# A change to a kernel

A Trainium2 kernel in raw Bass. Each change is traced through the code before it is run; then its result is given, and at the end why.

## The kernel

This version passes the check below. Lines that stand in the diff are not repeated here, as marked.

~~~python
from contextlib import ExitStack
import numpy as np
import concourse.bass as bass
from concourse import mybir
P = 128
B, S, D, L, H = 2, 1024, 256, 77, 1024
CHUNK = 512
NC = B * S // CHUNK
CB = S // CHUNK
T = CHUNK // P
KD = D // P
KH = H // P
# ... lines 13 to 18 stand in the diff
W1_SCALE = 2.0 ** -10
# ... lines 20 to 29 stand in the diff
    out_rows = out.rearrange("(c p t) d -> p c t d", c=NC, p=P)
    ctx = ExitStack()
    with ctx:
        def sb(name, shape, dt=f32):
            return ctx.enter_context(nc.sbuf_tensor(name, shape, dt))
        def sem(name):
            return ctx.enter_context(nc.semaphore(name))
# ... lines 37 to 43 stand in the diff
        bfc_sb = sb("bfc_sb", [L, D])
        mask_sb = sb("mask_sb", [P, BL], u8)
        scal = sb("scal", [P, 5])
        k0_sb = sb("k0_sb", [P, 2 * KD, H], u8)
# ... lines 48 to 53 stand in the diff
        ident = sb("ident", [P, P])
        ones = sb("ones", [P, P])
        wq_mean = sb("wq_mean", [P, 2, KD])
        wqc = sb("wqc", [P, KD, D])
        bq_wide = sb("bq_wide", [P, KD, P])
        KT = sb("KT", [P, KD, BL])
        VT = sb("VT", [P, KD, BL])
        G = sb("G", [P, KD, NC, L])
        key_bias = sb("key_bias", [P, NC, L])
        V2 = sb("V2", [L, NC, D])
        gates = sb("gates", [P, 2])
        gate_x = sb("gate_x", [P, NC])
        all_masked = sb("all_masked", [P, 4, B])
        signs = sb("signs", [P, 3, 2])
        weight_scale = sb("weight_scale", [P, 5])
# ... lines 69 to 78 stand in the diff
        neg_max = sb("neg_max", [P, T])
# ... lines 80 to 85 stand in the diff
        h1 = [sb(f"h1_{h}", [P, KH, CHUNK], f16) for h in ("hi", "lo")]
        h2 = [sb(f"h2_{h}", [P, KH, CHUNK], f16) for h in ("hi", "lo")]
        hid = [ctx.enter_context(nc.psum_tensor(f"hid{i}", [P, 512], f32)) for i in range(NF)]
        aux = [ctx.enter_context(nc.psum_tensor(f"aux{i}", [P, 512], f32)) for i in range(4)]
        ps_K, ps_V, ps_G, ps_qb = (h[:, 0:BL * n].rearrange("p (a b) -> p a b", a=n)
# ... lines 91 to 98 stand in the diff
        x_in = [sem(f"x_in{c}") for c in range(NC)]
        xT_in = sem("xT_in")
        k0_in, k1_in, k2_in = sem("k0_in"), [sem(f"k1_in{i}") for i in range(2)], sem("k2_in")
        ident_step = sem("ident_step")
        ones_set = sem("ones_set")
# ... lines 104 to 114 stand in the diff
                                                  sem("nT_lo_done"))
        hidden_mm, hi_done, lo_done = sem("hidden_mm"), sem("hi_done"), sem("lo_done")
# ... lines 117 to 133 stand in the diff
            with sp.Fori(0, NC - 1) as c:
                sp.wait_ge(scores_mm, c + 1)
                sp.dma_start(xT_sb[:], xT[:, bass.ds(c + 1, 1)]).then_inc(xT_in, 16)
                sp.wait_ge(rows_done, T * c + T)
                sp.dma_start(out_rows[:, bass.ds(c, 1)], x_sb[:, bass.ds(c, 1)]).then_inc(stored, 16)
            for t in range(T):
                sp.wait_ge(rows_done, T * (NC - 1) + t + 1)
                sp.dma_start(out_rows[:, NC - 1, t], x_sb[:, NC - 1, t]).then_inc(stored, 16)
# ... lines 142 to 153 stand in the diff
                nc.gpsimd.tensor_scalar(W1[:, k], k1_sb[:, k], weight_scale[:, 2:3], weight_scale[:, 3:4],
                                        ALU.mult, ALU.add).then_inc(W1_done, 1)
            pool.wait_ge(k2_in, 16)
# ... lines 157 to 213 stand in the diff
            mlp(NC - 1, False)
# ... lines 215 to 244 stand in the diff
                for t in range(T):
# ... lines 246 to 298 stand in the diff
                    dve.wait_ge(hi_done, HB * c + n + 1)
                    V.scalar_tensor_tensor(lo[:, n % KH], hid[n % NF][:, :], 0.0, hi[:, n % KH],
# ... lines 301 to 317 stand in the diff
            V.scalar_tensor_tensor(signs[:, 1], scal[:, 2:4], 0.0, signs[:, 0],
                                   ALU.is_gt, ALU.subtract).then_inc(setup_step, 1)
            dve.wait_ge(setup_step, 2)
            V.tensor_scalar(weight_scale[:, 0:1], signs[:, 1, 0:1], 2 * W0_SCALE, None, ALU.mult)
            V.tensor_scalar(weight_scale[:, 1:2], signs[:, 1, 0:1], -2 * W0_SCALE, None, ALU.mult)
# ... lines 323 to 339 stand in the diff
            dve.wait_ge(cols_in, 16)
            dve.wait_ge(ones_set, 1)
# ... lines 342 to 383 stand in the diff
        @block.tensor
        def _(pe):
            def query_scores(c):
                pe.wait_ge(xT_in, 16 * c + 16)
                for t in range(T):
                    for k in range(KD):
                        g = G[:, k, c] if isinstance(c, int) else G[:, k, bass.ds(c, 1)]
                        last = nc.tensor.matmul(ps_scores[:, t], xT_sb[:, k, t * P:(t + 1) * P], g,
                                                start=(k == 0), stop=(k == KD - 1))
# ... lines 393 to 454 stand in the diff
            for m in range(KD):
                for k in range(KD):
                    last = nc.tensor.matmul(ps_K[:, m], wkT_sb[:, k, m * P:(m + 1) * P], ctxT_sb[:, k],
                                            start=(k == 0), stop=(k == KD - 1))
            last.then_inc(kv_mm, 1)
            pe.wait_ge(wqc_done, KD)
            pe.wait_ge(KT_done, KD)
            for m in range(KD):
                for k in range(KD):
                    last = nc.tensor.matmul(ps_G[:, m], wqc[:, k, m * P:(m + 1) * P], KT[:, k],
                                            start=(k == 0), stop=(k == KD - 1))
            last.then_inc(kv_mm, 1)
            pe.wait_ge(bq_wide_done, KD)
# ... lines 468 to 481 stand in the diff
                for k in range(KD):
                    last = nc.tensor.matmul(ps_V2[0:L, b * D:(b + 1) * D], VT[:, k, b * L:(b + 1) * L], wfcT_sb[:, k],
                                            start=(k == 0), stop=(k == KD - 1))
            last.then_inc(kv_mm, 1)
            pe.wait_ge(ident_step, 2)
            transpose_probs(0)
# ... lines 488 to 496 stand in the diff
def kernel(**inputs):
    import concourse.bacc as bacc
    from concourse.bass_utils import run_bass_kernel_spmd
    a = {name: np.asarray(v) for name, v in inputs.items()}
    def tiles(m):
        return np.ascontiguousarray(m.reshape(m.shape[0] // P, P, m.shape[1]).transpose(1, 0, 2))
    x = a["x"].reshape(B * S, D)
    arrays = {
# ... lines 505 to 511 stand in the diff
        "bfc": a["L0_xattn_bfc"],
        "mask": a["mask_BxS2_bk0"].reshape(BL),
        "scalars": np.concatenate([a[n].reshape(1) for n in
                                   ("g_xattn", "g_ffn", "L0_ffn_s0", "L0_ffn_s1", "L0_ffn_s2")]),
        "k0": tiles(a["L0_ffn_k0"]),
        "k1": tiles(a["L0_ffn_k1"]),
        "k2": tiles(a["L0_ffn_k2"]),
    }
    arrays = {n: np.ascontiguousarray(v) for n, v in arrays.items()}
    nc = bacc.Bacc("TRN2", target_bir_lowering=False, num_devices=1)
    args = [nc.dram_tensor(n, v.shape, mybir.dt.from_np(v.dtype), kind="ExternalInput").ap()
            for n, v in arrays.items()]
    out = nc.dram_tensor("out", (B * S, D), mybir.dt.float32, kind="ExternalOutput").ap()
    flamingo_kernel(nc, *args, out)
    r = run_bass_kernel_spmd(nc, [arrays], core_ids=[0])
    return r.results[0]["out"].reshape(B, S, D)
~~~

## The check

Each version is built for the chip and then run in the instruction-level simulator with its race detector on. The run must end, and the outputs must be finite and agree with the reference within bounds. A version can fail by a data race, a semaphore race, a deadlock, NaN or inf, wrong values, a read of memory that it has not written, or a refusal by the build. The simulator fills memory that was never written with NaN and refuses most reads of bytes that still belong to an earlier tile.

## Change 1, to the kernel above

~~~diff
--- before.py
+++ after.py
@@ -13,6 +13,8 @@
 BL = B * L
 HB = 2 * KH
 TB = 512 // D
+HALVES = T // TB
+HALF = CHUNK // HALVES
 NF = 4
 N_SCALE = 2.0 ** 10
 W0_SCALE = 2.0 ** -4
@@ -20,10 +22,9 @@
 OUT_SCALE = 4.0 / (N_SCALE * W0_SCALE * W1_SCALE)
 MASKED = -1e30
 EPS = 1e-5
-RSQRT_GUESS = float(0x5F3759DF)
-LN_STEPS = 3 + 3 * 3
-ATTEND_STEPS = 2 * LN_STEPS + 8
-def flamingo_kernel(nc, x, xT, ctxT, wkT, wq, wfcT, bias_cols, bfc, mask, scalars, k0, k1, k2, out):
+RSTD_STEPS = 5
+ATTEND_STEPS = 2 * (2 + RSTD_STEPS) + HALVES + 3
+def flamingo_kernel(nc, x, xT, ctxT, wkT, wvT, wq, wfcT, bias_cols, bfc, mask, scalars, k0, k1, k2, out):
     f32, f16, u8, i32 = mybir.dt.float32, mybir.dt.float16, mybir.dt.uint8, mybir.dt.int32
     ALU, ACT, AX = mybir.AluOpType, mybir.ActivationFunctionType, mybir.AxisListType
     x_rows = x.rearrange("(c p t) d -> p c t d", c=NC, p=P)
@@ -37,7 +38,8 @@
         x_sb = sb("x_sb", [P, NC, T, D])
         xT_sb = sb("xT_sb", [P, KD, CHUNK])
         ctxT_sb = sb("ctxT_sb", [P, KD, BL])
-        wkT_sb = sb("wkT_sb", [P, KD, 2 * D])
+        wkT_sb = sb("wkT_sb", [P, KD, D])
+        wvT_sb = sb("wvT_sb", [P, KD, D])
         wq_sb = sb("wq_sb", [P, KD, D])
         wfcT_sb = sb("wfcT_sb", [P, KD, D])
         cols = sb("cols", [P, 6])
@@ -48,6 +50,7 @@
         k1_sb = sb("k1_sb", [P, KH, H], u8)
         k2_sb = sb("k2_sb", [P, KH, D], u8)
         W0 = sb("W0", [P, KD, H], f16)
+        W0_top = sb("W0_top", [P, KD, H], f16)
         W0_bottom = sb("W0_bottom", [P, KD, H], f16)
         W1 = sb("W1", [P, KH, H], f16)
         W2 = sb("W2", [P, KH, D], f16)
@@ -69,10 +72,10 @@
         out_gate = sb("out_gate", [P, 3])
         stats = sb("stats", [P, T, 6])
         mean_var = sb("mean_var", [P, T, 2])
-        rs_var = sb("rs_var", [P, T])
-        rs_half = sb("rs_half", [P, T], i32)
-        rs_y = sb("rs_y", [P, 4, T])
-        rs_t = sb("rs_t", [P, 2, T])
+        var_eps = sb("var_eps", [P, T])
+        std = sb("std", [P, T])
+        rstd_guess = sb("rstd_guess", [P, T])
+        newton = sb("newton", [P, 2, T])
         wait_bearer = sb("wait_bearer", [P, 1])
         rstd_q = sb("rstd_q", [P, T])
         scores = sb("scores", [P, T, L])
@@ -80,6 +83,7 @@
         probs = sb("probs", [P, T, L])
         prob_sum = sb("prob_sum", [P, T])
         row_scale = sb("row_scale", [P, 2, T])
+        rstd_n = sb("rstd_n", [P, T])
         probsT = sb("probsT", [L, CHUNK])
         xn = sb("xn", [P, T, D])
         nT = [sb(f"nT_{h}", [P, KD, CHUNK], f16) for h in ("hi", "lo")]
@@ -91,8 +95,8 @@
                                    for h, n in zip(hid, (KD, KD, KD, 1)))
         ps_V2 = aux[2]
         ps_scores = aux[0][:, 0:T * L].rearrange("p (t l) -> p t l", t=T)
-        ps_probsT = aux[1]
-        ps_nT = aux[0:2]
+        ps_probsT = [aux[1], aux[0]]
+        ps_nT = [aux[h][:, :].rearrange("p (k n) -> p k n", k=KD) for h in range(HALVES)]
         ps_rows = [aux[2 + t // TB][:, (t % TB) * D:(t % TB + 1) * D] for t in range(T)]
         ctx_in, wk_in, wv_in, wq_in, wfc_in = sem("ctx_in"), sem("wk_in"), sem("wv_in"), sem("wq_in"), sem("wfc_in")
         cols_in, scal_in, mask_in, bfc_in = sem("cols_in"), sem("scal_in"), sem("mask_in"), sem("bfc_in")
@@ -104,11 +108,13 @@
         setup_step = sem("setup_step")
         wqc_done, bq_wide_done = sem("wqc_done"), sem("bq_wide_done")
         kv_mm = sem("kv_mm")
+        key_bias_done = sem("key_bias_done")
         KT_done, VT_done, G_done, V2_done = sem("KT_done"), sem("VT_done"), sem("G_done"), sem("V2_done")
         gates_done, weight_scale_done = sem("gates_done"), sem("weight_scale_done")
-        W0_bottom_done, W0_done, W1_done, W2_done = (sem("W0_bottom_done"), sem("W0_done"),
+        W0_parts_done, W0_done, W1_done, W2_done = (sem("W0_parts_done"), sem("W0_done"),
                                                      sem("W1_done"), sem("W2_done"))
         attend_step = sem("attend_step")
+        std_done = sem("std_done")
         scores_mm, neg_max_done, probs_done = sem("scores_mm"), sem("neg_max_done"), sem("probs_done")
         probsT_mm, probsT_done, values_mm = sem("probsT_mm"), sem("probsT_done"), sem("values_mm")
         xn_done, nT_mm, nT_hi_done, nT_lo_done = (sem("xn_done"), sem("nT_mm"), sem("nT_hi_done"),
@@ -117,17 +123,21 @@
         rows_mm, rows_done = sem("rows_mm"), sem("rows_done")
         stored = sem("stored")
         block = ctx.enter_context(nc.Block())
+        def at(tensor, c):
+            return tensor[:, c] if isinstance(c, int) else tensor[:, bass.ds(c, 1)]
         @block.sync
         def _(sp):
             sp.dma_start(ctxT_sb[:], ctxT).then_inc(ctx_in, 16)
-            sp.dma_start(wkT_sb[:, :, 0:D], wkT[:, :, 0:D]).then_inc(wk_in, 16)
+            sp.dma_start(wkT_sb[:], wkT).then_inc(wk_in, 16)
+            sp.dma_start(wq_sb[:], wq).then_inc(wq_in, 16)
+            sp.dma_start(x_sb[:, 0], x_rows[:, 0]).then_inc(x_in[0], 16)
             sp.dma_start(xT_sb[:], xT[:, 0]).then_inc(xT_in, 16)
-            sp.dma_start(x_sb[:, 0], x_rows[:, 0]).then_inc(x_in[0], 16)
-            sp.dma_start(wkT_sb[:, :, D:2 * D], wkT[:, :, D:2 * D]).then_inc(wv_in, 16)
+            sp.dma_start(wvT_sb[:], wvT).then_inc(wv_in, 16)
             sp.dma_start(wfcT_sb[:], wfcT).then_inc(wfc_in, 16)
+            sp.dma_start(k0_sb[:], k0).then_inc(k0_in, 16)
             for i in range(2):
-                half = slice(i * KH // 2, (i + 1) * KH // 2)
-                sp.dma_start(k1_sb[:, half], k1[:, half]).then_inc(k1_in[i], 16)
+                part = slice(i * KH // 2, (i + 1) * KH // 2)
+                sp.dma_start(k1_sb[:, part], k1[:, part]).then_inc(k1_in[i], 16)
             sp.dma_start(k2_sb[:], k2).then_inc(k2_in, 16)
             for c in range(1, NC):
                 sp.dma_start(x_sb[:, c], x_rows[:, c]).then_inc(x_in[c], 16)
@@ -142,12 +152,18 @@
             sp.wait_ge(stored, 16 * (NC - 1 + T))
         @block.gpsimd
         def _(pool):
+            pool.dma_start(mask_sb[:], mask.partition_broadcast(P)).then_inc(mask_in, 16)
+            pool.dma_start(bfc_sb[:], bfc.partition_broadcast(L)).then_inc(bfc_in, 16)
             nc.gpsimd.memset(ones[:], 1.0).then_inc(ones_set, 1)
             nc.gpsimd.memset(ident[:], 0.0).then_inc(ident_step, 1)
             pool.wait_ge(ident_step, 1)
             nc.gpsimd.affine_select(out=ident[:], in_=ident[:], compare_op=ALU.not_equal, fill=1.0, base=0,
                                     pattern=[[-1, P]], channel_multiplier=1).then_inc(ident_step, 1)
             pool.wait_ge(weight_scale_done, 1)
+            pool.wait_ge(k0_in, 16)
+            for i, part in enumerate((W0_top, W0_bottom)):
+                nc.gpsimd.tensor_scalar(part[:], k0_sb[:, i * KD:(i + 1) * KD], weight_scale[:, i:i + 1], 0.0,
+                                        ALU.mult, ALU.add).then_inc(W0_parts_done, 1)
             for k in range(KH):
                 if k % (KH // 2) == 0:
                     pool.wait_ge(k1_in[k // (KH // 2)], 16)
@@ -157,57 +173,66 @@
             nc.gpsimd.tensor_scalar(W2[:], k2_sb[:], 2.0, -1.0, ALU.mult, ALU.add).then_inc(W2_done, 1)
         @block.scalar
         def _(act):
-            act.dma_start(wq_sb[:], wq).then_inc(wq_in, 16)
             act.dma_start(cols[:], bias_cols).then_inc(cols_in, 16)
             act.dma_start(scal[:], scalars.partition_broadcast(P)).then_inc(scal_in, 16)
-            act.dma_start(mask_sb[:], mask.partition_broadcast(P)).then_inc(mask_in, 16)
-            act.dma_start(bfc_sb[:], bfc.partition_broadcast(L)).then_inc(bfc_in, 16)
-            act.dma_start(k0_sb[:], k0).then_inc(k0_in, 16)
-            act.preload_act_table(ACT.Exp)
+            act.preload_act_table(ACT.Sqrt)
+            def root(c, which):
+                act.wait_ge(attend_step, ATTEND_STEPS * c + (3 if which == 0 else ATTEND_STEPS - RSTD_STEPS + 1))
+                nc.scalar.activation(std[:], var_eps[:], ACT.Sqrt).then_inc(std_done, 1)
             def exponentials(c):
-                act.wait_ge(neg_max_done, c + 1)
-                for t in range(T):
+                for t in range(T):
+                    if t % TB == 0:
+                        act.wait_ge(neg_max_done, HALVES * c + t // TB + 1)
                     nc.scalar.activation(probs[:, t], scores[:, t], ACT.Exp, bias=neg_max[:, t:t + 1], scale=1.0,
                                          accum_out=prob_sum[:, t:t + 1]).then_inc(probs_done, 1)
             def copy_probsT(c):
-                act.wait_ge(probsT_mm, c + 1)
-                nc.scalar.activation(probsT[:], ps_probsT[0:L, :], ACT.Copy).then_inc(probsT_done, 1)
+                for h in range(HALVES):
+                    act.wait_ge(probsT_mm, HALVES * c + h + 1)
+                    nc.scalar.activation(probsT[:, h * HALF:(h + 1) * HALF], ps_probsT[h][0:L, 0:HALF],
+                                         ACT.Copy).then_inc(probsT_done, 1)
             def split_hi(c):
-                for k in range(KD):
-                    act.wait_ge(nT_mm, KD * c + k + 1)
-                    nc.scalar.activation(nT[0][:, k], ps_nT[k][:, :], ACT.Copy, scale=N_SCALE).then_inc(nT_hi_done, 1)
+                for h in range(HALVES):
+                    act.wait_ge(nT_mm, HALVES * c + h + 1)
+                    nc.scalar.activation(nT[0][:, :, h * HALF:(h + 1) * HALF], ps_nT[h], ACT.Copy,
+                                         scale=N_SCALE).then_inc(nT_hi_done, 1)
             def mlp(c, attend_next):
                 for n in range(HB):
                     h = (h1, h2)[n // KH][0]
                     act.wait_ge(hidden_mm, HB * c + n + 1)
                     nc.scalar.activation(h[:, n % KH], hid[n % NF][:, :], ACT.Relu).then_inc(hi_done, 1)
+                    if attend_next and n == 8:
+                        root(c + 1, 0)
+                    if attend_next and n == 9:
+                        exponentials(c + 1)
                     if attend_next and n == 10:
-                        exponentials(c + 1)
-                    if attend_next and n == 11:
                         copy_probsT(c + 1)
+                    if attend_next and n == 12:
+                        root(c + 1, 1)
                     if attend_next and n == 14:
                         split_hi(c + 1)
             act.wait_ge(cols_in, 16)
             act.wait_ge(kv_mm, 1)
             for m in range(KD):
                 nc.scalar.activation(KT[:, m], ps_K[:, m], ACT.Identity, bias=cols[:, m:m + 1]).then_inc(KT_done, 1)
+            def copy_G(c):
+                keys = slice(c // CB * L, (c // CB + 1) * L)
+                nc.scalar.activation(G[:, :, c], ps_G[:, :, keys], ACT.Copy).then_inc(G_done, 1)
+            act.wait_ge(kv_mm, 2)
+            copy_G(0)
+            root(0, 0)
+            act.preload_act_table(ACT.Exp)
             act.wait_ge(scal_in, 16)
             nc.scalar.activation(gates[:], scal[:, 0:2], ACT.Tanh).then_inc(gates_done, 1)
-            act.wait_ge(kv_mm, 2)
-            for b in range(B):
-                for i in range(CB):
-                    nc.scalar.activation(G[:, :, b * CB + i], ps_G[:, :, b * L:(b + 1) * L],
-                                         ACT.Copy).then_inc(G_done, 1)
             act.wait_ge(kv_mm, 4)
             for m in range(KD):
                 nc.scalar.activation(VT[:, m], ps_V[:, m], ACT.Identity,
                                      bias=cols[:, KD + m:KD + m + 1]).then_inc(VT_done, 1)
-            act.wait_ge(k0_in, 16)
-            act.wait_ge(weight_scale_done, 1)
-            nc.scalar.activation(W0_bottom[:], k0_sb[:, KD:2 * KD], ACT.Copy,
-                                 scale=weight_scale[:, 1:2]).then_inc(W0_bottom_done, 1)
             exponentials(0)
+            act.preload_act_table(ACT.Sqrt)
             copy_probsT(0)
+            for c in range(1, NC):
+                copy_G(c)
+            root(0, 1)
             split_hi(0)
             with act.Fori(0, NC - 1) as c:
                 mlp(c, True)
@@ -215,30 +240,23 @@
         @block.vector
         def _(dve):
             V = nc.vector
-            def rsqrt_rows(base, dst):
-                V.tensor_scalar(rs_var[:], mean_var[:, :, 1], EPS, None, ALU.add).then_inc(attend_step, 1)
-                dve.wait_ge(attend_step, base + 1)
-                V.tensor_scalar(rs_half[:], rs_var[:].bitcast(i32), 1, None,
-                                ALU.logical_shift_right).then_inc(attend_step, 1)
+            def row_rstd(c, base, which, dst):
+                V.tensor_scalar(var_eps[:], mean_var[:, :, 1], EPS, None, ALU.add).then_inc(attend_step, 1)
+                dve.wait_ge(std_done, 2 * c + which + 1)
+                V.reciprocal(rstd_guess[:], std[:]).then_inc(attend_step, 1)
                 dve.wait_ge(attend_step, base + 2)
-                V.tensor_scalar(rs_y[:, 0].bitcast(i32), rs_half[:], -1.0, RSQRT_GUESS,
-                                ALU.mult, ALU.add).then_inc(attend_step, 1)
-                for i in range(3):
-                    y = rs_y[:, i]
-                    dve.wait_ge(attend_step, base + 3 * i + 3)
-                    V.tensor_tensor(rs_t[:, 0], y, y, ALU.mult).then_inc(attend_step, 1)
-                    dve.wait_ge(attend_step, base + 3 * i + 4)
-                    V.scalar_tensor_tensor(rs_t[:, 1], rs_t[:, 0], -0.5, rs_var[:],
-                                           ALU.mult, ALU.mult).then_inc(attend_step, 1)
-                    dve.wait_ge(attend_step, base + 3 * i + 5)
-                    V.scalar_tensor_tensor(dst if i == 2 else rs_y[:, i + 1], rs_t[:, 1], 1.5, y,
-                                           ALU.add, ALU.mult).then_inc(attend_step, 1)
-            def rows_of(c, t):
+                V.tensor_tensor(newton[:, 0], rstd_guess[:], rstd_guess[:], ALU.mult).then_inc(attend_step, 1)
+                dve.wait_ge(attend_step, base + 3)
+                V.scalar_tensor_tensor(newton[:, 1], newton[:, 0], -0.5, var_eps[:],
+                                       ALU.mult, ALU.mult).then_inc(attend_step, 1)
+                dve.wait_ge(attend_step, base + 4)
+                V.scalar_tensor_tensor(dst, newton[:, 1], 1.5, rstd_guess[:],
+                                       ALU.add, ALU.mult).then_inc(attend_step, 1)
+            def tile(c, t):
                 return x_sb[:, c, t] if isinstance(c, int) else x_sb[:, bass.ds(c, 1), t]
-            def query_rstd(c):
-                base = ATTEND_STEPS * c
-                for t in range(T):
-                    last = V.bn_stats(stats[:, t], rows_of(c, t))
+            def statistics(c, base):
+                for t in range(T):
+                    last = V.bn_stats(stats[:, t], tile(c, t))
                 last.then_inc(attend_step, 1)
                 dve.wait_ge(attend_step, base + 1)
                 V.tensor_copy(wait_bearer[:], scal[:, 0:1])
@@ -246,53 +264,54 @@
                     last = V.bn_aggr(mean_var[:, t], stats[:, t])
                 last.then_inc(attend_step, 1)
                 dve.wait_ge(attend_step, base + 2)
-                rsqrt_rows(base + 2, rstd_q[:])
+            def query_rstd(c):
+                base = ATTEND_STEPS * c
+                statistics(c, base)
+                row_rstd(c, base + 2, 0, rstd_q[:])
             def softmax_max(c):
-                base = ATTEND_STEPS * c + 2 + LN_STEPS
+                base = ATTEND_STEPS * c + 2 + RSTD_STEPS
                 dve.wait_ge(attend_step, base)
                 dve.wait_ge(scores_mm, c + 1)
-                bias = key_bias[:, c] if isinstance(c, int) else key_bias[:, bass.ds(c, 1)]
-                for t in range(T):
-                    last = V.scalar_tensor_tensor(scores[:, t], ps_scores[:, t], rstd_q[:, t:t + 1], bias,
-                                                  ALU.mult, ALU.add)
-                last.then_inc(attend_step, 1)
-                dve.wait_ge(attend_step, base + 1)
-                V.reduce_max(neg_max[:], scores[:], AX.X, negate=True).then_inc(neg_max_done, 1)
+                for h in range(HALVES):
+                    tiles = range(h * TB, (h + 1) * TB)
+                    for t in tiles:
+                        last = V.scalar_tensor_tensor(scores[:, t], ps_scores[:, t], rstd_q[:, t:t + 1],
+                                                      at(key_bias, c), ALU.mult, ALU.add)
+                    last.then_inc(attend_step, 1)
+                    dve.wait_ge(attend_step, base + h + 1)
+                    V.reduce_max(neg_max[:, tiles[0]:tiles[-1] + 1], scores[:, tiles[0]:tiles[-1] + 1], AX.X,
+                                 negate=True).then_inc(neg_max_done, 1)
             def residual_and_norm(c):
-                base = ATTEND_STEPS * c + 3 + LN_STEPS
+                base = ATTEND_STEPS * c + 2 + RSTD_STEPS + HALVES
                 dve.wait_ge(probs_done, T * c + T)
                 V.reciprocal(row_scale[:, 0], prob_sum[:]).then_inc(attend_step, 1)
                 dve.wait_ge(attend_step, base + 1)
-                gate = gate_x[:, c:c + 1] if isinstance(c, int) else gate_x[:, bass.ds(c, 1)]
-                V.tensor_scalar(row_scale[:, 1], row_scale[:, 0], gate, None, ALU.mult).then_inc(attend_step, 1)
+                V.tensor_scalar(row_scale[:, 1], row_scale[:, 0], at(gate_x, c), None,
+                                ALU.mult).then_inc(attend_step, 1)
                 dve.wait_ge(attend_step, base + 2)
                 for t in range(T):
                     if t % TB == 0:
-                        dve.wait_ge(values_mm, T // TB * c + t // TB + 1)
-                    last = V.scalar_tensor_tensor(rows_of(c, t), ps_rows[t], row_scale[:, 1, t:t + 1], rows_of(c, t),
+                        dve.wait_ge(values_mm, HALVES * c + t // TB + 1)
+                    last = V.scalar_tensor_tensor(tile(c, t), ps_rows[t], row_scale[:, 1, t:t + 1], tile(c, t),
                                                   ALU.mult, ALU.add)
                 last.then_inc(attend_step, 1)
                 dve.wait_ge(attend_step, base + 3)
                 V.tensor_copy(wait_bearer[:], scal[:, 0:1])
-                for t in range(T):
-                    last = V.bn_stats(stats[:, t], rows_of(c, t))
-                last.then_inc(attend_step, 1)
-                dve.wait_ge(attend_step, base + 4)
-                V.tensor_copy(wait_bearer[:], scal[:, 0:1])
-                for t in range(T):
-                    last = V.bn_aggr(mean_var[:, t], stats[:, t])
-                last.then_inc(attend_step, 1)
-                dve.wait_ge(attend_step, base + 5)
-                rsqrt_rows(base + 5, row_scale[:, 0])
-                dve.wait_ge(attend_step, base + 5 + LN_STEPS)
-                for t in range(T):
-                    V.tensor_scalar(xn[:, t], rows_of(c, t), mean_var[:, t, 0:1], row_scale[:, 0, t:t + 1],
+                statistics(c, base + 3)
+                row_rstd(c, base + 5, 1, rstd_n[:])
+                dve.wait_ge(attend_step, base + 5 + RSTD_STEPS)
+                for t in range(T):
+                    V.tensor_scalar(xn[:, t], tile(c, t), mean_var[:, t, 0:1], rstd_n[:, t:t + 1],
                                     ALU.subtract, ALU.mult).then_inc(xn_done, 1)
             def split_lo(c):
-                for k in range(KD):
-                    dve.wait_ge(nT_hi_done, KD * c + k + 1)
-                    V.scalar_tensor_tensor(nT[1][:, k], ps_nT[k][:, :], N_SCALE, nT[0][:, k],
+                for h in range(HALVES):
+                    cols_h = slice(h * HALF, (h + 1) * HALF)
+                    dve.wait_ge(nT_hi_done, HALVES * c + h + 1)
+                    V.scalar_tensor_tensor(nT[1][:, :, cols_h], ps_nT[h], N_SCALE, nT[0][:, :, cols_h],
                                            ALU.mult, ALU.subtract).then_inc(nT_lo_done, 1)
+            def output_rows(c, t, rows):
+                V.scalar_tensor_tensor(tile(c, t), rows, out_gate[:, 2:3], tile(c, t),
+                                       ALU.mult, ALU.add).then_inc(rows_done, 1)
             def mlp(c, attend_next):
                 for n in range(HB):
                     hi, lo = (h1, h2)[n // KH]
@@ -301,17 +320,19 @@
                                            ALU.max, ALU.subtract).then_inc(lo_done, 1)
                     if attend_next and n == 8:
                         query_rstd(c + 1)
-                    if attend_next and n == 9:
                         softmax_max(c + 1)
-                    if attend_next and n == 12:
+                    if attend_next and n == 11:
                         residual_and_norm(c + 1)
                     if attend_next and n == 14:
                         split_lo(c + 1)
                 for t in range(T):
-                    if t % TB == 0:
-                        dve.wait_ge(rows_mm, T // TB * c + t // TB + 1)
-                    V.scalar_tensor_tensor(rows_of(c, t), ps_rows[t], out_gate[:, 2:3], rows_of(c, t),
-                                           ALU.mult, ALU.add).then_inc(rows_done, 1)
+                    if attend_next:
+                        if t % TB == 0:
+                            dve.wait_ge(rows_mm, HALVES * c + t // TB + 1)
+                        output_rows(c, t, ps_rows[t])
+                    else:
+                        dve.wait_ge(rows_mm, HALVES * (NC - 1) + t + 1)
+                        output_rows(c, t, hid[t][:, 0:D])
             dve.wait_ge(scal_in, 16)
             V.tensor_scalar(signs[:, 0], scal[:, 2:4], 0.0, None, ALU.is_lt).then_inc(setup_step, 1)
             dve.wait_ge(setup_step, 1)
@@ -323,17 +344,11 @@
             V.tensor_scalar(weight_scale[:, 2:3], signs[:, 1, 1:2], 2 * W1_SCALE, None, ALU.mult)
             V.tensor_scalar(weight_scale[:, 3:4], signs[:, 1, 1:2], -W1_SCALE, None,
                             ALU.mult).then_inc(weight_scale_done, 1)
-            V.tensor_tensor(signs[:, 2], signs[:, 1], scal[:, 2:4], ALU.mult).then_inc(setup_step, 1)
-            dve.wait_ge(setup_step, 3)
-            V.scalar_tensor_tensor(out_gate[:, 0:1], signs[:, 2, 0:1], OUT_SCALE, signs[:, 2, 1:2],
-                                   ALU.mult, ALU.mult).then_inc(setup_step, 1)
-            dve.wait_ge(setup_step, 4)
-            V.tensor_tensor(out_gate[:, 1:2], out_gate[:, 0:1], scal[:, 4:5], ALU.mult).then_inc(setup_step, 1)
             dve.wait_ge(wq_in, 16)
             V.reduce_sum(wq_mean[:, 0], wq_sb[:], AX.X).then_inc(setup_step, 1)
-            dve.wait_ge(setup_step, 6)
+            dve.wait_ge(setup_step, 3)
             V.tensor_scalar(wq_mean[:, 1], wq_mean[:, 0], -1.0 / D, None, ALU.mult).then_inc(setup_step, 1)
-            dve.wait_ge(setup_step, 7)
+            dve.wait_ge(setup_step, 4)
             for k in range(KD):
                 V.tensor_scalar(wqc[:, k], wq_sb[:, k], wq_mean[:, 1, k:k + 1], None,
                                 ALU.add).then_inc(wqc_done, 1)
@@ -342,42 +357,51 @@
             for k in range(KD):
                 V.tensor_scalar(bq_wide[:, k], ones[:], cols[:, 2 * KD + k:2 * KD + k + 1], None,
                                 ALU.mult).then_inc(bq_wide_done, 1)
+            dve.wait_ge(x_in[0], 16)
+            query_rstd(0)
+            def add_mask(c):
+                keys = slice(c // CB * L, (c // CB + 1) * L)
+                V.scalar_tensor_tensor(key_bias[:, c], mask_sb[:, keys], MASKED, ps_qb[:, 0, keys],
+                                       ALU.mult, ALU.add).then_inc(key_bias_done, 1)
             dve.wait_ge(mask_in, 16)
+            dve.wait_ge(kv_mm, 3)
+            add_mask(0)
+            dve.wait_ge(key_bias_done, 1)
+            softmax_max(0)
+            for c in range(1, NC):
+                add_mask(c)
+            V.tensor_tensor(signs[:, 2], signs[:, 1], scal[:, 2:4], ALU.mult).then_inc(setup_step, 1)
             V.tensor_reduce(all_masked[:, 0], mask_sb[:].rearrange("p (b l) -> p b l", b=B), AX.X,
                             ALU.min).then_inc(setup_step, 1)
+            dve.wait_ge(setup_step, 6)
+            V.scalar_tensor_tensor(out_gate[:, 0:1], signs[:, 2, 0:1], OUT_SCALE, signs[:, 2, 1:2],
+                                   ALU.mult, ALU.mult).then_inc(setup_step, 1)
+            V.tensor_scalar(all_masked[:, 1], all_masked[:, 0], -1.0, 1.0, ALU.mult, ALU.add).then_inc(setup_step, 1)
             dve.wait_ge(setup_step, 8)
-            V.tensor_scalar(all_masked[:, 1], all_masked[:, 0], -1.0, 1.0, ALU.mult, ALU.add).then_inc(setup_step, 1)
-            dve.wait_ge(setup_step, 9)
+            V.tensor_tensor(out_gate[:, 1:2], out_gate[:, 0:1], scal[:, 4:5], ALU.mult).then_inc(setup_step, 1)
             V.reciprocal(all_masked[:, 2], all_masked[:, 1]).then_inc(setup_step, 1)
             dve.wait_ge(setup_step, 10)
             V.tensor_tensor(all_masked[:, 3], all_masked[:, 2], all_masked[:, 2], ALU.subtract).then_inc(setup_step, 1)
+            dve.wait_ge(gates_done, 1)
+            V.tensor_tensor(out_gate[:, 2:3], out_gate[:, 1:2], gates[:, 1:2], ALU.mult)
             dve.wait_ge(setup_step, 11)
-            dve.wait_ge(gates_done, 1)
             for c in range(NC):
-                V.tensor_tensor(gate_x[:, c:c + 1], all_masked[:, 3, c // CB:c // CB + 1], gates[:, 0:1], ALU.add)
-            V.tensor_tensor(out_gate[:, 2:3], out_gate[:, 1:2], gates[:, 1:2], ALU.mult).then_inc(setup_step, 1)
-            dve.wait_ge(x_in[0], 16)
-            query_rstd(0)
-            dve.wait_ge(kv_mm, 3)
-            for c in range(NC):
-                keys = slice(c // CB * L, (c // CB + 1) * L)
-                last = V.scalar_tensor_tensor(key_bias[:, c], mask_sb[:, keys], MASKED, ps_qb[:, 0, keys],
-                                              ALU.mult, ALU.add)
+                last = V.tensor_tensor(gate_x[:, c:c + 1], all_masked[:, 3, c // CB:c // CB + 1], gates[:, 0:1],
+                                       ALU.add)
             last.then_inc(setup_step, 1)
-            dve.wait_ge(setup_step, 13)
-            softmax_max(0)
             dve.wait_ge(bfc_in, 16)
             dve.wait_ge(kv_mm, 5)
             for c in range(NC):
                 V.tensor_tensor(V2[:, c], ps_V2[0:L, c // CB * D:(c // CB + 1) * D], bfc_sb[:],
                                 ALU.add).then_inc(V2_done, 1)
-            dve.wait_ge(W0_bottom_done, 1)
-            V.scalar_tensor_tensor(W0[:], k0_sb[:, 0:KD], weight_scale[:, 0:1], W0_bottom[:],
-                                   ALU.mult, ALU.add).then_inc(W0_done, 1)
+            dve.wait_ge(W0_parts_done, 2)
+            V.tensor_tensor(W0[:], W0_top[:], W0_bottom[:], ALU.add).then_inc(W0_done, 1)
+            dve.wait_ge(setup_step, 12)
             residual_and_norm(0)
             split_lo(0)
             for c in range(1, NC):
                 dve.wait_ge(x_in[c], 16)
+            dve.wait_ge(key_bias_done, NC)
             with dve.Fori(0, NC - 1) as c:
                 mlp(c, True)
             mlp(NC - 1, False)
@@ -393,62 +417,66 @@
                 last.then_inc(scores_mm, 1)
             def transpose_probs(c):
                 for t in range(T):
+                    h, i = t // TB, t % TB
                     pe.wait_ge(probs_done, T * c + t + 1)
-                    last = nc.tensor.transpose(ps_probsT[0:L, t * P:(t + 1) * P], probs[:, t], ident[:])
-                last.then_inc(probsT_mm, 1)
+                    last = nc.tensor.transpose(ps_probsT[h][0:L, i * P:(i + 1) * P], probs[:, t], ident[:])
+                    if i == TB - 1:
+                        last.then_inc(probsT_mm, 1)
             def attend_values(c):
-                pe.wait_ge(probsT_done, c + 1)
-                v2 = V2[:, c] if isinstance(c, int) else V2[:, bass.ds(c, 1)]
-                for t in range(T):
-                    last = nc.tensor.matmul(ps_rows[t][:, :], probsT[:, t * P:(t + 1) * P], v2,
+                for t in range(T):
+                    if t % TB == 0:
+                        pe.wait_ge(probsT_done, HALVES * c + t // TB + 1)
+                    last = nc.tensor.matmul(ps_rows[t][:, :], probsT[:, t * P:(t + 1) * P], at(V2, c),
                                             start=True, stop=True)
                     if t % TB == TB - 1:
                         last.then_inc(values_mm, 1)
             def transpose_xn(c):
-                pe.wait_ge(xn_done, T * c + T)
-                for k in range(KD):
-                    for t in range(T):
-                        last = nc.tensor.transpose(ps_nT[k][:, t * P:(t + 1) * P], xn[:, t, k * P:(k + 1) * P],
-                                                   ident[:])
+                for h in range(HALVES):
+                    pe.wait_ge(xn_done, T * c + TB * (h + 1))
+                    for k in range(KD):
+                        for i in range(TB):
+                            last = nc.tensor.transpose(ps_nT[h][:, k, i * P:(i + 1) * P],
+                                                       xn[:, h * TB + i, k * P:(k + 1) * P], ident[:])
                     last.then_inc(nT_mm, 1)
             def mlp(c, attend_next):
-                pe.wait_ge(nT_lo_done, KD * c + KD)
                 for m in range(KH):
                     if m >= NF:
                         pe.wait_ge(lo_done, HB * c + m - NF + 1)
-                    for k in range(KD):
-                        for half in range(2):
-                            last = nc.tensor.matmul(hid[m % NF][:, :], W0[:, k, m * P:(m + 1) * P], nT[half][:, k],
-                                                    start=(k == 0 and half == 0), stop=(k == KD - 1 and half == 1))
+                    for part, ready in enumerate((nT_hi_done, nT_lo_done)):
+                        if m == 0:
+                            pe.wait_ge(ready, HALVES * c + HALVES)
+                        for k in range(KD):
+                            last = nc.tensor.matmul(hid[m % NF][:, :], W0[:, k, m * P:(m + 1) * P], nT[part][:, k],
+                                                    start=(k == 0 and part == 0), stop=(k == KD - 1 and part == 1))
                     last.then_inc(hidden_mm, 1)
+                pe.wait_ge(W1_done, KH)
                 for m in range(KH):
                     if attend_next and m == 1:
                         query_scores(c + 1)
+                    if attend_next and m == 3:
+                        transpose_probs(c + 1)
                     if attend_next and m == 4:
-                        transpose_probs(c + 1)
-                    if attend_next and m == 5:
                         attend_values(c + 1)
                     if attend_next and m == 7:
                         transpose_xn(c + 1)
-                    if m > 0:
-                        pe.wait_ge(lo_done, HB * c + KH + m - NF + 1)
-                    for k in range(KH):
-                        if m == 0:
-                            pe.wait_ge(lo_done, HB * c + max(k + 1, KH - NF + 1))
-                        if isinstance(c, int) and c == 0 and m == 0:
-                            pe.wait_ge(W1_done, k + 1)
-                        for half in range(2):
-                            last = nc.tensor.matmul(hid[m % NF][:, :], W1[:, k, m * P:(m + 1) * P], h1[half][:, k],
-                                                    start=(k == 0 and half == 0), stop=(k == KH - 1 and half == 1))
+                    pe.wait_ge(lo_done, HB * c + KH + m - NF + 1)
+                    for part, ready in enumerate((hi_done, lo_done)):
+                        for k in range(KH):
+                            if m == 0:
+                                pe.wait_ge(ready, HB * c + k + 1)
+                            last = nc.tensor.matmul(hid[m % NF][:, :], W1[:, k, m * P:(m + 1) * P], h1[part][:, k],
+                                                    start=(k == 0 and part == 0), stop=(k == KH - 1 and part == 1))
                     last.then_inc(hidden_mm, 1)
-                for t in range(T):
-                    for k in range(KH):
-                        if t == 0:
-                            pe.wait_ge(lo_done, HB * c + KH + k + 1)
-                        for half in range(2):
-                            last = nc.tensor.matmul(ps_rows[t][:, :], h2[half][:, k, t * P:(t + 1) * P], W2[:, k],
-                                                    start=(k == 0 and half == 0), stop=(k == KH - 1 and half == 1))
-                    if t % TB == TB - 1:
+                pe.wait_ge(W2_done, 1)
+                for t in range(T):
+                    rows = ps_rows[t] if attend_next else hid[t][:, 0:D]
+                    for part, ready in enumerate((hi_done, lo_done)):
+                        for k in range(KH):
+                            if t == 0:
+                                pe.wait_ge(ready, HB * c + KH + k + 1)
+                            last = nc.tensor.matmul(rows, h2[part][:, k, t * P:(t + 1) * P], W2[:, k],
+                                                    start=(k == 0 and part == 0), stop=(k == KH - 1 and part == 1))
+                    if not attend_next or t % TB == TB - 1:
                         last.then_inc(rows_mm, 1)
             pe.wait_ge(ctx_in, 16)
             pe.wait_ge(wk_in, 16)
@@ -468,14 +496,14 @@
             for k in range(KD):
                 last = nc.tensor.matmul(ps_qb[:, 0], bq_wide[:, k], KT[:, k], start=(k == 0), stop=(k == KD - 1))
             last.then_inc(kv_mm, 1)
+            pe.wait_ge(G_done, 1)
+            query_scores(0)
             pe.wait_ge(wv_in, 16)
             for m in range(KD):
                 for k in range(KD):
-                    last = nc.tensor.matmul(ps_V[:, m], wkT_sb[:, k, D + m * P:D + (m + 1) * P], ctxT_sb[:, k],
+                    last = nc.tensor.matmul(ps_V[:, m], wvT_sb[:, k, m * P:(m + 1) * P], ctxT_sb[:, k],
                                             start=(k == 0), stop=(k == KD - 1))
             last.then_inc(kv_mm, 1)
-            pe.wait_ge(G_done, NC)
-            query_scores(0)
             pe.wait_ge(wfc_in, 16)
             pe.wait_ge(VT_done, KD)
             for b in range(B):
@@ -488,9 +516,8 @@
             pe.wait_ge(V2_done, NC)
             attend_values(0)
             transpose_xn(0)
+            pe.wait_ge(G_done, NC)
             pe.wait_ge(W0_done, 1)
-            pe.wait_ge(W1_done, KH)
-            pe.wait_ge(W2_done, 1)
             with pe.Fori(0, NC - 1) as c:
                 mlp(c, True)
             mlp(NC - 1, False)
@@ -505,7 +532,8 @@
         "x": x,
         "xT": x.reshape(NC, P, T, KD, P).transpose(4, 0, 3, 2, 1).reshape(P, NC, KD, CHUNK),
         "ctxT": tiles(a["ctx_1024"].reshape(BL, D).T),
-        "wkT": tiles(a["L0_xattn_Wk"].T),
+        "wkT": tiles(a["L0_xattn_Wk"][:D].T),
+        "wvT": tiles(a["L0_xattn_Wk"][D:].T),
         "wq": tiles(a["L0_xattn_Wq"]),
         "wfcT": tiles(a["L0_xattn_Wfc"].T),
         "bias_cols": np.concatenate([a["L0_xattn_bk"].reshape(-1, P).T, a["L0_xattn_bq"].reshape(-1, P).T], 1),
~~~

### Trace

1. Hunks in diff order, no judgement.
- Constants: HALVES = T//TB = 2, HALF = 256, RSTD_STEPS = 5, ATTEND_STEPS = 2*7+2+3 = 19; new argument wvT.
- SBUF: wkT_sb is split into wkT_sb and wvT_sb; W0_top, var_eps, std, rstd_guess, newton, rstd_n are added.
- PSUM: ps_probsT = [aux1, aux0]; ps_nT is a per-half view of aux0/aux1.
- Semaphores: key_bias_done, W0_parts_done, std_done.
- sync/gpsimd/scalar: DMAs move queue; Pool makes both W0 parts; ACT gets root, halves, and table preloads.
- vector: Sqrt plus one Newton step, halves, setup reordered, last-chunk output from hid[t].
- tensor: halves, hi pass then lo pass, waits moved, last chunk's rows in hid[t][:, 0:D].
- host: wkT and wvT arrays.

2. attend_step counts. `statistics` adds 2, `row_rstd` adds 5, softmax_max adds 2, and the residual part adds 3+2+5. The total is 19, equal to ATTEND_STEPS. root(c,0) waits 19c+3, the var_eps increment. root(c,1) waits 19c+15; the residual base is 9, base+5 is 14, and var_eps makes 15. `V.reciprocal(rstd_guess[:], std[:])` waits std_done 2c+which+1. Each Newton read waits on the step just before it. std is rewritten only after a later attend_step, past the reciprocal. All agree.

3. setup_step: signs 1 and 2, reduce_sum 3, wq_mean 4, signs[:,2] 5, tensor_reduce 6, then 7 and 8, 9 and 10, 11, gate_x 12. The waits 3, 4, 6, 8, 10, 11, 12 each cover the operands read next. out_gate[:,2:3] is written before the increment to 12, on the same in-order engine.

4. Is setup free of a cycle? DVE in query_rstd(0) needs std_done 1, which ACT gives after kv_mm 2. That needs wqc_done and KT_done, both earlier. kv_mm 3 needs bq_wide_done, issued before query_rstd(0). PE query_scores(0) needs G_done 1, given by copy_G(0) ahead of root(0,0). ACT then passes kv_mm 4 and reaches exponentials(0). DVE's V2 needs kv_mm 5, which needs VT_done. No cycle stands.

5. Setup banks: K, V, G and qb sit in hid0 to hid3. The late copy_G reads hid2, closed by `pe.wait_ge(G_done, NC)`. The late add_mask reads hid3, ahead of W0_done on DVE, which PE waits for. V2 in aux2 is closed by V2_done before attend_values(0).

6. aux0 under the probability transposes: could t=2 overwrite scores still being read? exp of t=2 waits neg_max_done 2c+2, after every stt that reads ps_scores, and PE waits probs_done 4c+3. Ordered. For t=0, aux1 was last read by split_lo, waited for at m=0 of the first layer. transpose_xn into aux0 follows probsT_done 2c+2 in attend_values. ACT copying aux1 runs beside PE on aux0, different banks.

7. Main loop hooks, chunk c to c+1. PE m=1 issues scores; DVE after n=8 uses them. ACT n=9 needs hidden_mm 10 (m=1), and exponentials then feed PE m=3. ACT n=10 needs hidden_mm 11 (m=2), and copy_probsT feeds PE m=4. DVE n=11 needs hi_done 12 (m=3), then values_mm, then std from ACT n=12 (m=4, lo_done +9). PE m=7 waits xn_done, then lo_done +12, given before the residual. ACT n=14 needs m=6. It moves without deadlock.

8. hid reuse in the layers. First layer m>=4 waits lo_done m-3. Second layer m waits HB*c+KH+m-3: m=0 waits +5 (n=4 drained), m=4 waits +9 (n=8), m=7 waits +12 (n=11). After m=7, PE therefore knows only that n<=11 is drained. hid0 to hid3 then hold n=12 to 15. For attend_next chunks the W2 rows go to aux2/aux3, and the t=0 lo pass waits up to +16 before the next chunk touches hid.

9. Last chunk: does `rows = ps_rows[t] if attend_next else hid[t][:, 0:D]` wait for hid[0] to be drained? With c=3, HB*c=48. The t=0, part 0, k=0 wait is `pe.wait_ge(ready, HB * c + KH + k + 1)` with ready = hi_done, value 57, i.e. n=8. The matmul then writes hid[0] with start=True. hid[0] holds n=12, from m=4. Its readers are ACT's Relu (hi_done 61) and DVE's `V.scalar_tensor_tensor(lo[:, n % KH], hid[n % NF][:, :], ...` (lo_done 61). PE's strongest previous lo_done wait is 60.

10. Can another wait close that? W2_done comes from Pool and is old. hi_done 61 is first demanded at k=4, after the k=0 to 3 writes. lo_done 61 comes only at part 1, k=4. With attend_next false, no xn_done or probs wait lies between. PE program order gives nothing about ACT or DVE. So the write to hid[0] at k=0 is unordered with both reads of n=12, in the same bank and quadrants; the PSUM page of the Trainium skill makes such an overlap a collision as well. For t=1 to 3 all lo_done waits to 64 have passed, so only t=0 is open.

11. Remaining places. rows_mm in the last chunk: 6 from earlier chunks, then DVE waits 6+t+1, matching one increment per t. DVE reads hid[t] while PE writes hid[t+1], different banks. W0_top and W0_bottom are written by Pool under W0_parts_done 2. Sqrt and Exp alternate in the loop; the ScalarE page of the Trainium skill says the back end places the loads. `at(gate_x, c)` with an int yields gate_x[:, 0] without the trailing unit dimension as a pointer scalar; no printed line settles whether the builder takes that. SBUF growth is a few KiB.

12. Weighing: the counts and loop order hold. The missing order on hid[0] in the final mlp exists on every schedule as an absent edge, though in time DVE would normally be well ahead, so values may come out right. The gate_x shape is a smaller build risk. The forecast is that the race detector reports PE's final-row write against the n=12 read of hid[0].

Verdict before the run: it fails with a data race (chance of passing: 12 in 100).

### Result

The version was refused by the build.

~~~text
AssertionError: ap=AP(tensor=SBTensorHandle(name='gate_x', shape=VecI64([128, 4]), dtype=dt.float32, base_partition=0, manual_sbuf_range=None, manual_base_name=None, donated_from=None), offset=0, ap=[[4, 128]], const_val=None, runtime_checks=(), dep_tracking_offset=None)
  line 553, in kernel: flamingo_kernel(nc, *args, out)
  line 240, in flamingo_kernel: @block.vector
  line 400, in _: residual_and_norm(0)
  line 289, in residual_and_norm: V.tensor_scalar(row_scale[:, 1], row_scale[:, 0], at(gate_x, c), None,
~~~

## Trying a fix

Step 11 raised the refused slice: `at(gate_x, 0)` leaves one [4, 128] axis, so `c:c + 1` must return. Steps 9 and 10 found `hid[0]` undrained: lo_done is known to 60, and n=12 needs 61. The last chunk needs that wait before its rows.

~~~diff
--- before.py
+++ after.py
@@ -287,5 +287,6 @@
                 V.reciprocal(row_scale[:, 0], prob_sum[:]).then_inc(attend_step, 1)
                 dve.wait_ge(attend_step, base + 1)
-                V.tensor_scalar(row_scale[:, 1], row_scale[:, 0], at(gate_x, c), None,
+                gate = gate_x[:, c:c + 1] if isinstance(c, int) else at(gate_x, c)
+                V.tensor_scalar(row_scale[:, 1], row_scale[:, 0], gate, None,
                                 ALU.mult).then_inc(attend_step, 1)
                 dve.wait_ge(attend_step, base + 2)
@@ -469,4 +470,6 @@
                     last.then_inc(hidden_mm, 1)
                 pe.wait_ge(W2_done, 1)
+                if not attend_next:
+                    pe.wait_ge(lo_done, HB * c + HB - NF + 1)
                 for t in range(T):
                     rows = ps_rows[t] if attend_next else hid[t][:, 0:D]
~~~

The slice gives the scalar a [P, 1] shape for chunk 0, and the loop form is as before. The wait for 61 covers DVE's read of n=12, and DVE reached it only after hi_done 61, so ACT's read is covered too. DVE needs nothing from the rows to get there, so no cycle arises. The remaining risk is an unprinted shape rule or a hidden race in the reordered setup. Chance of passing: 82 in 100.

The patched version passed the check.

The run confirms that the slice lets the build through and that the patched version has no fault the check sees; it was not run on a chip. The slice cures the refusal and keeps `at` for `key_bias`, `V2` and the loop. The wait for lo_done 61 adds the order that steps 9 and 10 found missing, but no run tested it alone. It gives up the overlap of the last chunk's first hi matmuls with the draining of n=12.

## Why change 1 failed

The deciding rule is that a pointer scalar is a `[P, 1]` operand, which the Vector engine page of the Trainium skill states; the builder's assertion refuses the slice without its free dimension while tracing. The removed line protected this operand by slicing with `c:c + 1` for an int. `key_bias` and `V2` have three dimensions, so the int index still leaves [P, L] or [L, D], and `at` is sound there.

On a chip. The build refuses this version, so no program exists and nothing reaches a chip.

The trace in hindsight. Step 11 reached the deciding operand, that `at(gate_x, c)` yields `gate_x[:, 0]` "without the trailing unit dimension", but left it open as something "no printed line settles", and step 12 ranked it "a smaller build risk". The diff's removed line `gate_x[:, c:c + 1]`, the neighbours `rstd_q[:, t:t + 1]` and `out_gate[:, 2:3]`, and the `[P, 1]` rule showed it before the run. A refusal by the build also precedes any race.

The race of steps 9 and 10 recounts correctly, but the build's refusal kept it from being run in this version. The patched version closes it with a wait for 48+16-4+1 = 61. Since no run had the slice cured without that wait, the race is a likely second fault, not one that a run has shown.

To carry over. When a helper replaces several slicing expressions, expand it for each tensor's rank with an int index: on a [P, n] tensor `[:, c]` loses the unit dimension that a `[P, 1]` scalar operand needs, where `[:, c:c + 1]` kept it. Rank such a build refusal ahead of any race found.
